# A change to a kernel

A Trainium2 kernel in raw Bass. Each change is traced through the code before it is run; then its result is given, and at the end why.

## The inputs

The reference program's inputs, by name, type and shape:

~~~text
L0_attn_x: float32 [16, 512, 256]
L0_attn_Wr: float32 [256, 256]
L0_attn_Wk: float32 [256, 256]
L0_attn_Wv: float32 [256, 256]
L0_attn_Wo: float32 [256, 256]
L0_attn_W1: float32 [1024, 256]
L0_attn_b1: float32 [1024]
L0_attn_W2: float32 [256, 1024]
L0_attn_b2: float32 [256]
L0_attn_ln1_g: float32 [256]
L0_attn_ln1_b: float32 [256]
L0_attn_ln2_g: float32 [256]
L0_attn_ln2_b: float32 [256]
L0_ffn_We: float32 [8, 256, 256]
L0_ffn_be: float32 [8, 256]
L0_ffn_Wg: float32 [256, 8]
L0_ffn_bg: float32 [8]
~~~

## The kernel

This version passes the check below. Parts that the changes do not touch are left out, as marked.

~~~python
import itertools
from contextlib import ExitStack
import concourse.bass as bass
from concourse import mybir
F32 = mybir.dt.float32
F32R = mybir.dt.float32r
U32 = mybir.dt.uint32
ALU = mybir.AluOpType
ACT = mybir.ActivationFunctionType
P = 128
B, T, D, F, E = 16, 512, 256, 1024, 8
STEPS = 16
N = STEPS * B
CHUNKS = T // STEPS
TILES = N // P
DK = D // P
FK = F // P
# ... lines 18 to 25 left out
COL_H2 = COL_H1 + FK * B
# ... lines 27 to 29 left out
LAG_Y = 1
LAG_S = 3
LAG_Z = 5
LAG_M = 6
LAG_F = 7
LIF_BEATS = CHUNKS + 4
FIRST_STEADY = LAG_F
LAST_FULL = CHUNKS - 1 + LAG_Y
LAST_BEAT = CHUNKS - 1 + LAG_F
FIRST_TAIL = CHUNKS + LAG_S
C_B1, C_B2, C_G1, C_BE1 = 0, FK, FK + DK, FK + 2 * DK
C_BG = C_BE1 + DK
C_IOTA = C_BG + TILES * E
C_ID = C_IOTA + E
C_G2 = C_ID + P
C_BE2 = C_G2 + D
C_BEXP = C_BE2 + TILES * D
C_ALL = C_BEXP + D
PIECE = DK * D
PIECE0 = DK * (D + E)
W1_PIECES = DK * F // PIECE
W2_PIECES = FK * D // PIECE
PIECES = W1_PIECES + W2_PIECES + E
RAW_SLOTS = 6
WARM = 5
BRIDGE = 14
BRIDGE_ATTN, BRIDGE_T, BRIDGE_W1 = 46, 4, 8
BRIDGE_Y = 12
TERM_SLOTS = E - 2
ROW_HH, ROW_LH, ROW_HL = 0, 32, 64
STACK = ROW_HL + E
STEADY = dict(y=(0, 1, 2, 3, 4), y_low=5, z_sum=5, spikes_h1=(), fin_sum=5,
              gate=(6, 7, 8, 9, 10, 11, 12, 13, 14, 15, 17, 19), add_e0=(18, 22),
              ln1_sum=8, ln1_stats=(9, 9), ln1_aggr=10, ln1_norm=12, x1_low=19,
# ... lines 64 to 83 stand in the diff
        self.k = k
    @property
    def edge(self):
        return self.k < FIRST_STEADY or self.k > LAST_FULL
    @property
    def split_y(self):
        return self.k >= FIRST_STEADY and self.has(LAG_RKV)
    @property
    def late(self):
        return self.k > LAST_FULL
    @property
    def ahead(self):
        return self.late and Beat(self.k - 1).late and self.has(LAG_S)
    @property
    def tail(self):
        return self.k >= FIRST_TAIL
    @property
    def last_m(self):
        return self.k == LAST_BEAT - LAG_F + LAG_M
    @property
    def early(self):
        return self.k < FIRST_STEADY
    @property
    def dve_spikes(self):
        return FK if self.edge else 0
    def value(self, per, lag, add=0):
        return per * (self.k - lag) + add
    def has(self, lag):
        return 0 <= self.k - lag < CHUNKS + (lag == LAG_X)
    def lif(self):
        return 0 <= self.k < LIF_BEATS
    def chunk(self, lag):
        return self.value(1, lag)
    def slot(self, lag, slots):
        return (self.k - lag) % slots
    def fills(self, add=0):
        done = lambda lag: min(max(self.k - lag, 0), CHUNKS)
        return 3 * done(LAG_RKV) + 4 * done(LAG_Y) + done(LAG_S) + add
    def w2_fills(self):
        return self.fills(-4 if Beat(self.k - 1).has(LAG_Y) else 0)
    def loads(self, lag, slots):
        return 16 * ((self.k - lag) // slots + 1)
def some(n):
    return n > 0
def build(nc, x_T, x_tok, w_rkv, w_o, w_1, w_2, w_e0, w_e, consts, out):
    with ExitStack() as ctx:
        def sb(name, shape, dt=F32):
            return ctx.enter_context(nc.sbuf_tensor(name, shape, dt))
        def sem(name):
            return ctx.enter_context(nc.semaphore(name))
# ... lines 134 to 138 left out
        w2_hi, w2_lo = sb("w2_hi", [P, FK * D], F32R), sb("w2_lo", [P, FK * D], F32R)
# ... lines 140 to 151 left out
        xa = sb("xa", [P, TILES, D])
# ... lines 153 to 156 left out
        x1n = sb("x1n", [P, TILES, D])
        x1 = sb("x1", [P, 4, DK, N])
        x1_hi, x1_lo = sb("x1_hi", [P, DK, N], F32R), sb("x1_lo", [P, DK, N], F32R)
        s1 = sb("s1", [P, FK, N], F32R)
# ... lines 161 to 166 left out
        odd_sum = sb("odd_sum", [P, 2, TILES, D])
        acc = sb("acc", [P, 2, TILES, D])
        res = sb("res", [P, TILES, D])
# ... lines 170 to 176 left out
        gate = sb("gate", [P, 2, TILES, E])
        gate_parts = sb("gate_parts", [P, TILES, STACK], F32R)
        gate_T = sb("gate_T", [STACK, TILES, P], F32R)
        stats = [sb(f"stats{i}", [P, TILES, 6]) for i in range(4)]
        mv = [sb(f"mv{i}", [P, TILES, 2]) for i in range(4)]
        veps = [sb(f"veps{i}", [P, TILES]) for i in range(4)]
        shift = [sb(f"shift{i}", [P, TILES]) for i in range(4)]
        rstd = [sb(f"rstd{i}", [P, TILES]) for i in range(4)]
        ps_proj = ctx.enter_context(nc.psum_tensor("ps_proj", [P, 2, 2, N], F32))
        ps_attn = ctx.enter_context(nc.psum_tensor("ps_attn", [P, 2, 256], F32))
        ps_zx = ctx.enter_context(nc.psum_tensor("ps_zx", [P, 2, 256], F32))
        ps_e0 = ctx.enter_context(nc.psum_tensor("ps_e0", [P, TILES, 512], F32))
        ps_e = ctx.enter_context(nc.psum_tensor("ps_e", [P, 2, TILES, D], F32))
        consts_loaded = sem("consts_loaded")
        wrkv_loaded = [sem(f"wrkv_loaded{f}") for f in range(3)]
        wrkv_hi_ready, wrkv_lo_ready = sem("wrkv_hi_ready"), sem("wrkv_lo_ready")
        x_hi_ready, x_lo_ready = sem("x_hi_ready"), sem("x_lo_ready")
        xt_lowered = sem("xt_lowered")
        bias_hi_ready, bias_lo_ready = sem("bias_hi_ready"), sem("bias_lo_ready")
        wo_loaded, wo_hi_ready, wo_lo_ready = sem("wo_loaded"), sem("wo_hi_ready"), sem("wo_lo_ready")
        y_hi_ready, y_lo_ready = sem("y_hi_ready"), sem("y_lo_ready")
        raw_loaded = [sem(f"raw_loaded{i}") for i in range(RAW_SLOTS)]
        split_hi, w1_low_ready, low_written = sem("split_hi"), sem("w1_low_ready"), sem("low_written")
# ... lines 200 to 206 stand in the diff
        state_steps = sem("state_steps")
        y_steps, attn_done, ln1_steps = sem("y_steps"), sem("attn_done"), sem("ln1_steps")
        x1n_ready, x1T_done, x1_ready = sem("x1n_ready"), sem("x1T_done"), sem("x1_ready")
        x1_hi_ready, x1_lo_ready = sem("x1_hi_ready"), sem("x1_lo_ready")
        s1_ready = sem("s1_ready")
        z_ready, zT_done, xb_ready = sem("z_ready"), sem("zT_done"), sem("xb_ready")
        ln2_steps, ln3_steps = sem("ln2_steps"), sem("ln3_steps")
        x3T_done, x3_hi_ready, x3_lo_ready = sem("x3T_done"), sem("x3_hi_ready"), sem("x3_lo_ready")
        rstd_ready = [sem(f"rstd_ready{i}") for i in range(4)]
        e0_done, expert_done = sem("e0_done"), sem("expert_done")
        gate_steps, gexp_ready = sem("gate_steps"), sem("gexp_ready")
        gateT_done, gateT_ready, bias_done = sem("gateT_done"), sem("gateT_ready"), sem("bias_done")
        e0_added, term_ready = sem("e0_added"), sem("term_ready")
        first_added, last_added, second_added = sem("first_added"), sem("last_added"), sem("second_added")
        even_added, odd_added = sem("even_added"), sem("odd_added")
        fin_steps, x3_ready, res_ready = sem("fin_steps"), sem("x3_ready"), sem("res_ready")
        Y_STEPS, LN1_STEPS, LN2_STEPS, LN3_STEPS, GATE_STEPS, FIN_STEPS = 2, 6, 8, 5, 15, 7
        ADDED = 16 * (E // 2 - 1)
        GATES_DONE = 13
        def experts_of(fill):
            if fill == E - 2:
                return (E - 1,), range(TILES)
# ... lines 229 to 234 left out
                s = slice(p * PIECE, (p + 1) * PIECE)
                return w_1[:, s], w1_hi[:, s], w1_lo[:, s], PIECE
            p -= W1_PIECES
            if p < W2_PIECES:
                s = slice(p * PIECE, (p + 1) * PIECE)
                return w_2[:, s], w2_hi[:, s], w2_lo[:, s], PIECE
            p -= W2_PIECES
            if p == 0:
                return w_e0, we0_hi[:, :], we0_lo[:, :], PIECE0
            return w_e[p - 1], we_hi[:, p - 1, :], we_lo[:, p - 1, :], PIECE
        def pieces_in(k):
            per = {-2: range(0, 4), -1: range(4, 6), 0: range(6, 9), 1: range(9, 12), 2: range(12, 15), 3: range(15, 16)}
            return per.get(k, range(0))
        def negated(p):
            return p >= W1_PIECES
        def lowered_in(k):
            return [p for p in pieces_in(k - 1) if negated(p)]
        def bias_bank(k):
            return ps_attn if Beat(k).late else ps_zx
        def expert_bank(b, fill):
            if not b.tail:
                return ps_e[:, (b.slot(LAG_M, 2) * (E - 1) + fill) % 2]
            i = ((E - 1) * (b.k - FIRST_TAIL) + fill) % 4
# ... lines 258 to 264 stand in the diff
        block = ctx.enter_context(nc.Block())
        @block.sync
        def _(sp):
            def load_xt(b):
                if some(b.value(1, LAG_X + 1)):
                    sp.wait_ge(x_lo_ready, b.value(1, LAG_X + 1))
                s = b.slot(LAG_X, 2)
                sp.dma_start(xt[:, s], x_T[b.chunk(LAG_X)]).then_inc(xt_loaded[s], 16)
            def beat(b):
                if b.has(LAG_X) and b.k != LAG_X + 1:
                    load_xt(b)
                if b.k == LAG_X:
                    for f in range(3):
                        sp.dma_start(wrkv_raw[:, f, :], w_rkv[f]).then_inc(wrkv_loaded[f], 16)
                for p in pieces_in(b.k):
                    src, _, _, n = pieces_of(p)
                    if p >= RAW_SLOTS and not negated(p - RAW_SLOTS):
                        sp.wait_ge(w1_low_ready, p - RAW_SLOTS + 1)
                    if p >= RAW_SLOTS and negated(p - RAW_SLOTS):
                        sp.wait_ge(low_written, p - RAW_SLOTS - W1_PIECES + 1)
                    sp.dma_start(term[:, p % RAW_SLOTS, 0:n], src).then_inc(raw_loaded[p % RAW_SLOTS], 16)
                if b.k == LAG_X:
                    load_xt(Beat(LAG_X + 1))
                    sp.dma_start(cst[:], consts).then_inc(consts_loaded, 16)
                    sp.dma_start(wo[:], w_o).then_inc(wo_loaded, 16)
                if b.has(LAG_Y - 1):
                    if some(b.value(LN1_STEPS, LAG_Y, 1)):
                        sp.wait_ge(ln1_steps, b.value(LN1_STEPS, LAG_Y, 1))
                    sp.dma_start(xa[:], x_tok[b.chunk(LAG_Y - 1)]).then_inc(xa_loaded, 16)
                if b.has(LAG_Z - 1):
                    if some(b.value(LN2_STEPS, LAG_Z, LN2_STEPS)):
# ... lines 296 to 300 left out
        def _(pe):
# ... lines 302 to 309 left out
            def proj_bank(b, fill):
                if some(b.fills(fill - 1)):
# ... lines 312 to 327 left out
            def attn(b):
                pe.wait_ge(y_steps, b.value(Y_STEPS, LAG_Y, Y_STEPS))
                if some(b.value(DK, LAG_Y)):
                    pe.wait_ge(x1_ready, b.value(DK, LAG_Y))
                if some(b.value(1, LAG_M)):
# ... lines 333 to 353 left out
            def x1_T(b):
                pe.wait_ge(x1n_ready, b.value(1, LAG_Y, 1))
                transpose4(ps_attn, lambda k, j: x1n[:, j, k * P:(k + 1) * P], x1T_done)
# ... lines 357 to 359 left out
            def w2(b, fill):
                bank = proj_bank(b, fill)
                pe.wait_ge(s1_ready, b.value(FK, LAG_S, FK))
                for e in range(DK):
                    for ft in range(FK):
                        for part, wp in enumerate((w2_hi, w2_lo)):
                            c = ft * D + e * P
                            mm = pe.matmul(ps_proj[:, bank, e, :], wp[:, c:c + P], s1[:, ft, :],
                                           start=(ft == 0 and part == 0), stop=(ft == FK - 1 and part == 1))
# ... lines 369 to 393 left out
            def expert0(b):
                pe.wait_ge(x3_lo_ready, b.value(1, LAG_M, 1))
                if some(b.value(2, LAG_M)):
# ... lines 397 to 402 left out
            def expert(b, fill):
                if b.tail and (b.k > FIRST_TAIL or fill > 1):
                    if b.k == FIRST_TAIL and fill < 4:
                        pe.wait_ge(proj_read, b.fills())
                    elif b.last_m and fill == E - 2:
# ... lines 408 to 410 left out
                elif some(b.value(E - 1, LAG_M, fill - 1)):
# ... lines 412 to 420 left out
            def gates_T(b):
                pe.wait_ge(gate_steps, b.value(GATE_STEPS, LAG_M, GATE_STEPS))
                if Beat(b.k - 1).late:
                    pe.wait_ge(fin_steps, b.value(FIN_STEPS, LAG_F, 1))
# ... lines 425 to 436 left out
            def z_T(b):
                pe.wait_ge(z_ready, b.value(2, LAG_Z, 2))
                if Beat(b.k - 1).late:
                    pe.wait_ge(x3_lo_ready, b.value(1, LAG_Z))
                elif b.has(LAG_F):
                    pe.wait_ge(fin_steps, b.value(FIN_STEPS, LAG_F, 1))
# ... lines 443 to 450 left out
            def tail(b):
# ... lines 452 to 466 left out
                after = Beat(b.k + 1)
# ... lines 468 to 470 left out
            def beat(b):
                edge = b.edge
                if b.tail:
                    if b.has(LAG_M):
                        tail(b)
                    return
                if b.k == LAG_S + 1:
                    pe.wait_ge(x1_ready, b.value(DK, LAG_Y))
                    bridge(ps_attn[:, 0, :], BRIDGE_Y)
                if b.has(LAG_Z) and edge and b.k < FIRST_STEADY:
                    z_T(b)
                if b.has(LAG_M) and b.k > LAG_M and not Beat(b.k - 1).late:
                    expert0(b)
                if b.has(LAG_Z) and edge and b.k > FIRST_STEADY:
                    z_T(b)
                if b.has(LAG_RKV) and not edge:
# ... lines 487 to 494 left out
                if b.has(LAG_Z) and not edge:
                    z_T(b)
                fill = 0
                if b.has(LAG_RKV):
                    for f in range(3):
                        if f == 2 or edge:
# ... lines 501 to 506 left out
                if b.has(LAG_Y) and b.early:
# ... lines 508 to 510 left out
                if b.has(LAG_S) and b.ahead:
                    for part in (0, 1):
                        expert(b, part)
                if b.has(LAG_S):
                    if b.k == LAG_S:
# ... lines 516 to 518 left out
                if b.has(LAG_M) and not b.early and not b.ahead:
                    expert(b, 0)
                if b.has(LAG_Y) and not b.early:
                    x1_T(b)
                if b.has(LAG_M) and not b.early:
                    for part in ((2,) if b.ahead else (1, 2)):
                        expert(b, part)
                if b.has(LAG_Y):
# ... lines 527 to 529 left out
                    if b.has(LAG_Z) and b.early:
                        x3_T(b)
                    w1(b, fill, (2, 3))
                if b.k == LAG_M - 1:
                    pe.wait_ge(low_written, PIECES - W1_PIECES)
                    expert0(Beat(LAG_M))
                    for part in (0, 1):
                        expert(Beat(LAG_M), part)
                if b.has(LAG_M):
                    for part in ((2, 3) if b.early else (3,)):
                        expert(b, part)
                if b.has(LAG_Z) and not b.early and not b.late:
                    x3_T(b)
                if b.has(LAG_M):
# ... lines 544 to 548 left out
                    after = Beat(b.k + 1)
                    if b.late and not after.tail:
                        expert0(after)
                    biases(b)
                    if b.late and after.tail:
# ... lines 554 to 558 left out
        def _(act):
# ... lines 560 to 576 left out
            def read_x1(b):
                slot = b.slot(LAG_Y, 4)
                if b.has(LAG_M) and not b.early:
                    read_expert(b, 0)
                act.wait_ge(x1T_done, b.value(1, LAG_Y, 1))
                if some(b.value(2, LAG_Y + 4, 2)):
                    act.wait_ge(z_ready, b.value(2, LAG_Y + 4, 2))
                if some(b.fills()):
# ... lines 585 to 590 left out
            def read_expert(b, fill):
                act.wait_ge(expert_done, b.value(E - 1, LAG_M, fill + 1))
                experts, tiles = experts_of(fill)
                bank = expert_bank(b, fill)
                for e in experts:
                    if e == 1:
                        if some(b.value(FIN_STEPS, LAG_M + 1)):
                            act.wait_ge(fin_steps, b.value(FIN_STEPS, LAG_M + 1))
                    elif some(b.value(ADDED, LAG_M + 1, 16 * (e // 2))):
                        act.wait_ge(odd_added if e % 2 else even_added, b.value(ADDED, LAG_M + 1, 16 * (e // 2)))
                if fill == 0:
                    act.wait_ge(gate_steps, b.value(GATE_STEPS, LAG_M, GATES_DONE))
                for e in experts:
                    for j in tiles:
                        dst = odd_sum[:, b.slot(LAG_M, 2), j, :] if e == 1 else term[:, e - 2, j * D:(j + 1) * D]
                        src = bank[:, e - experts[0] if len(experts) == 2 else j, :]
                        last = nc.scalar.activation(dst, src, ACT.Identity,
                                                    scale=gate[:, b.slot(LAG_M, 2), j, e:e + 1])
                last.then_inc(term_ready, 1)
# ... lines 610 to 622 left out
            def read_x3(b):
                act.wait_ge(x3T_done, b.value(1, LAG_Z, 1))
                if some(b.value(E - 1, LAG_Z + 2, E - 1)):
# ... lines 626 to 631 left out
            def high_y(b):
                if some(b.value(1, LAG_Y)):
                    act.wait_ge(attn_done, b.value(1, LAG_Y))
                copy(y_hi[:], y).then_inc(y_hi_ready, 1)
            def weight_low(p):
                _, _, lo, n = pieces_of(p)
                act.wait_ge(raw_lowered[p % RAW_SLOTS], 16 * ((p - W1_PIECES) // RAW_SLOTS + 1))
                negative(lo, term[:, p % RAW_SLOTS, 0:n]).then_inc(low_written, 1)
            def norm_x1(b):
                act.wait_ge(ln1_steps, b.value(LN1_STEPS, LAG_Y, LN1_STEPS))
                normalised(0, x1n, x1n).then_inc(x1n_ready, 1)
            def norm_x3(b):
                act.wait_ge(ln3_steps, b.value(LN3_STEPS, LAG_Z, LN3_STEPS))
                if b.has(LAG_M):
                    act.wait_ge(e0_added, b.value(2, LAG_M, 2))
                if some(b.value(1, LAG_Z)):
                    act.wait_ge(x3T_done, b.value(1, LAG_Z))
                normalised(2, x3, w).then_inc(x3_ready, 1)
            def weigh(b):
                act.wait_ge(gate_steps, b.value(GATE_STEPS, LAG_M, 7))
                nc.scalar.activation(gexp[:], gdiff[:], ACT.Exp).then_inc(gexp_ready, 1)
            def turned_gates(b):
                act.wait_ge(gateT_done, b.value(1, LAG_M, 1))
                if some(b.value(1, LAG_M)):
                    act.wait_ge(bias_done, b.value(1, LAG_M))
                copy(gate_T[:], ps_attn[0:STACK, :, 0:P]).then_inc(gateT_ready, 1)
            def leave(b):
# ... lines 659 to 680 stand in the diff
                    leave(b)
            def beat(b):
                if b.tail:
                    tail(b)
                    return
                if b.k == LAG_M:
                    act.wait_ge(low_written, PIECES - W1_PIECES)
                fill = 0
                if b.split_y:
                    act.wait_ge(y_steps, b.value(Y_STEPS, LAG_Y, Y_STEPS))
                    high_y(b)
                if b.has(LAG_RKV):
                    if b.has(LAG_Y):
                        act.wait_ge(y_steps, b.value(Y_STEPS, LAG_Y, Y_STEPS))
                    for f in range(3):
                        to_lif(b, f, 2 * f * B, 2, None)
                        if b.has(LAG_Y) and b.early and f == (0 if b.k == LAG_Y else 1):
                            norm_x1(b)
                        if b.k == LAG_RKV and f < 2:
                            for p in pieces_in(LAG_X)[1 + 2 * f:3 + 2 * f]:
                                weight_high(p)
                    fill += 3
                if b.has(LAG_M):
# ... lines 704 to 708 left out
                if b.has(LAG_Y) and not b.early:
                    norm_x1(b)
                if b.has(LAG_Y) and b.early and b.k > LAG_Y:
# ... lines 712 to 714 left out
                if b.has(LAG_M) and b.early:
                    for part in (0, 1):
                        read_expert(b, part)
                if b.ahead:
                    for part in (0, 1):
                        read_expert(b, part)
                if b.has(LAG_S):
# ... lines 722 to 725 left out
                if b.has(LAG_Z) and b.early:
                    norm_x3(b)
                if b.has(LAG_Y) and not b.early:
                    read_x1(b)
                elif b.has(LAG_M) and not b.early and not b.ahead:
                    read_expert(b, 0)
                if b.has(LAG_M) and not b.early and not b.ahead:
                    read_expert(b, 1)
                if b.has(LAG_Y):
                    if b.has(LAG_S):
                        act.wait_ge(s1_ready, b.value(FK, LAG_S, FK))
# ... lines 737 to 740 left out
                if b.has(LAG_Z) and b.early:
                    read_x3(b)
                if b.has(LAG_M) and not b.early:
                    read_expert(b, 2)
# ... lines 745 to 748 left out
                if b.has(LAG_Z) and not b.early:
# ... lines 750 to 752 left out
                if b.has(LAG_M):
                    for part in ((2, 3) if b.early else (3,)):
                        read_expert(b, part)
# ... lines 756 to 758 left out
                    act.wait_ge(wo_loaded, 16)
                    copy(wo_hi[:], wo[:]).then_inc(wo_hi_ready, 1)
                    act.wait_ge(consts_loaded, 16)
                    negative(bias_stack[:], bias_raw).then_inc(bias_hi_ready, 1)
                if b.has(LAG_Z) and not b.early and not b.late:
                    read_x3(b)
                if b.has(LAG_M):
                    turned_gates(b)
                if b.k == LAG_X:
                    split_x(b)
                    for f in range(3):
                        act.wait_ge(wrkv_loaded[f], 16)
                        negative(wrkv_hi[:, f, :], wrkv_raw[:, f, :]).then_inc(wrkv_hi_ready, 1)
                if not b.has(LAG_Y):
                    for p in pieces_in(b.k)[:1 if b.k == LAG_X else E]:
                        weight_high(p)
                if b.has(LAG_X) and b.k > LAG_X + 1:
                    low_x(b)
                if b.has(LAG_M):
                    for part in (4, 5, 6):
                        read_expert(b, part)
                        if part == 4 and b.has(LAG_Z) and b.late:
                            read_x3(b)
# ... lines 782 to 788 stand in the diff
            def spikes_view(slot, tile, tiles):
                return U[:, slot, :, tile * B:(tile + tiles) * B]
            def lif_part(b, c0, c1):
                s = b.k % 2
                done = lif
                before = b.value(2 * STEPS, 0)
                def membrane(t):
                    if some(before + 2 * t):
                        dve.wait_ge(done, before + 2 * t)
                    v.scalar_tensor_tensor(out=U[:, s, t, c0:c1], in0=V[:, c0:c1], scalar=0.5,
                                           in1=U[:, s, t, c0:c1], op0=ALU.mult, op1=ALU.add).then_inc(done, 1)
                def reset(t):
                    dve.wait_ge(done, before + 2 * t + 1)
                    u = U[:, s, t, c0:c1]
                    v.scalar_tensor_tensor(out=V[:, c0:c1], in0=u, scalar=THRESHOLD, in1=u,
                                           op0=ALU.is_lt, op1=ALU.mult).then_inc(done, 1)
                return membrane, reset
            def after(sem_, per, lag, b, n):
                dve.wait_ge(sem_, b.value(per, lag, n))
            def z_sum(b, k):
                if k == 0:
                    if some(b.value(1, LAG_Z)):
                        dve.wait_ge(zT_done, b.value(1, LAG_Z))
# ... lines 812 to 817 left out
            def state_step(b, n):
                batch, part = divmod(n, 2 + BATCH)
                steps = slice(BATCH * batch, BATCH * (batch + 1))
                if some(b.value(STATE_STEPS, 0, n)):
# ... lines 822 to 827 left out
                elif part == 1:
# ... lines 829 to 831 left out
                else:
                    t = BATCH * batch + part - 2
                    if t == 0 and some(b.value(Y_STEPS, LAG_Y, Y_STEPS)):
# ... lines 835 to 838 left out
            def state_in_lif(b, slot):
                if not 0 <= b.k < CHUNKS:
# ... lines 841 to 844 left out
                elif slot >= 7 and batch < STEPS // BATCH - 1 and part < 2 + BATCH:
                    state_step(b, (2 + BATCH) * batch + part)
            def y_stage(b, step):
                if step < STATE_TAIL:
                    state_step(Beat(b.k - LAG_Y), STATE_STEPS - STATE_TAIL + step)
                    return
                after(state_steps, STATE_STEPS, LAG_Y, b, STATE_STEPS)
                if some(b.value(1, LAG_Y)):
# ... lines 853 to 868 left out
            def ln1_sum(b):
                dve.wait_ge(attn_done, b.value(1, LAG_Y, 1))
                dve.wait_ge(xa_loaded, b.value(16, LAG_Y, 16))
                if some(b.value(1, LAG_Y)):
                    dve.wait_ge(x1T_done, b.value(1, LAG_Y))
                v.tensor_tensor(x1n[:], xa[:], ps_attn[:], ALU.add).then_inc(ln1_steps, 1)
            def ln2_scale(b, j):
                if j == 0 and some(b.value(1, LAG_Z)):
# ... lines 877 to 882 left out
            def x1_low(b):
                dve.wait_ge(x1_ready, b.value(DK, LAG_Y, DK))
                dve.wait_ge(x1_hi_ready, b.value(DK, LAG_Y, DK))
                if some(b.fills()):
# ... lines 887 to 889 left out
            def x3_low(b):
                dve.wait_ge(x3_hi_ready, b.value(1, LAG_Z, 1))
                s = b.slot(LAG_Z, 2)
                if some(b.value(E - 1, LAG_Z + 2, E - 1)):
# ... lines 894 to 896 left out
            def gate_stage(b, step):
# ... lines 898 to 911 left out
                if step == 3:
                    chain(5)
                    v.tensor_copy(top_atf[:], top_at[:, :, 0:2]).then_inc(gate_steps, 1)
                    if some(b.value(1, LAG_M)):
# ... lines 916 to 937 left out
                if step == 9:
                    chain(12)
                    if some(b.value(E - 1, LAG_M + 2, E - 1)):
# ... lines 941 to 943 left out
                if step == 10:
                    chain(GATES_DONE)
                    if some(b.value(1, LAG_M)):
# ... lines 947 to 954 left out
            def add_e0(b, j):
                if j == 0:
                    dve.wait_ge(gate_steps, b.value(GATE_STEPS, LAG_M, GATES_DONE))
                    if some(b.value(FIN_STEPS, LAG_M + 1)):
                        dve.wait_ge(fin_steps, b.value(FIN_STEPS, LAG_M + 1))
                v.scalar_tensor_tensor(out=acc[:, b.slot(LAG_M, 2), j, :], in0=ps_e0[:, j, 0:D],
                                       scalar=gate[:, b.slot(LAG_M, 2), j, 0:1], in1=x3[:, j, :],
                                       op0=ALU.mult, op1=ALU.add).then_inc(e0_added, 1)
            def add_expert(b, fill):
# ... lines 964 to 966 left out
                total = acc[:, b.slot(LAG_M, 2)]
# ... lines 968 to 971 left out
                if fill == E - 2:
                    for j in tiles:
                        v.scalar_tensor_tensor(out=res_of(Beat(b.k + 1))[:, j, :], in0=bank[:, j, :],
                                               scalar=gate[:, b.slot(LAG_M, 2), j, experts[0]:experts[0] + 1],
                                               in1=total[:, j, :], op0=ALU.mult, op1=ALU.add).then_inc(fin_steps, 1)
                    return
                j, = tiles
                for n, e in enumerate(experts):
                    if n > 0:
                        dve.wait_ge(first_added, fill - 1)
                    op = v.scalar_tensor_tensor(out=total[:, j, :], in0=bank[:, n, :],
                                                scalar=gate[:, b.slot(LAG_M, 2), j, e:e + 1], in1=total[:, j, :],
                                                op0=ALU.mult, op1=ALU.add)
                    if n == 0:
                        op.then_inc(first_added, 1)
                op.then_inc(last_added, 1)
            def fin_stage(b, step):
                chain = lambda n: after(fin_steps, FIN_STEPS, LAG_F, b, n)
                if step == 0:
                    dve.wait_ge(bias_done, b.value(1, LAG_F, 1))
                    dve.wait_ge(term_ready, b.value(E - 1, LAG_F, E - 1))
                    last_term = term[:, E - 3, 0:PIECE].rearrange("p (j d) -> p j d", j=TILES)
                    v.tensor_tensor(last_term, last_term, bias_bank(b.k - 1)[:], ALU.add).then_inc(fin_steps, 1)
# ... lines 995 to 1003 stand in the diff
                        if b.k == LAST_BEAT or j == 0:
                            chain(2 if b.k < LAST_BEAT else j + 1)
                        bn_stats(3, j, res_of(b)[:, j, :], fin_steps)
                if step == 3:
                    if b.k == LAST_BEAT:
                        dve.wait_ge(res_ready, b.value(1, LAG_F))
                    bn_aggr(b, 3, fin_steps, FIN_STEPS, LAG_F, 4)
                if step == 4:
                    mean_shift(b, 3, fin_steps, LAG_F)
            def split_w1(b, slot):
                if slot >= 0 and slot % 8 == 5 and slot // 8 < len(pieces_in(b.k - 1)):
                    p = pieces_in(b.k - 1)[slot // 8]
                    if not negated(p):
                        _, hi, lo, n = pieces_of(p)
                        dve.wait_ge(split_hi, p + 1)
                        v.tensor_tensor(lo, term[:, p % RAW_SLOTS, 0:n], hi.bitcast(F32),
                                        ALU.subtract).then_inc(w1_low_ready, 1)
            def x_low_second():
                dve.wait_ge(x_hi_ready, 2)
                v.scalar_tensor_tensor(out=x_lo[:], in0=xt[:, 1], scalar=-1.0, in1=x_hi[:].bitcast(F32),
                                       op0=ALU.mult, op1=ALU.subtract).then_inc(x_lo_ready, 1)
            def bias_low():
# ... lines 1026 to 1029 left out
            def next_sum(b):
                dve.wait_ge(lif, b.value(2 * STEPS, 0, 2 * STEPS))
                z_sum(Beat(b.k + 1), 0)
                z_sum(Beat(b.k + 1), 1)
            def tail(b):
# ... lines 1035 to 1039 left out
                if b.k == FIRST_TAIL:
# ... lines 1041 to 1054 left out
                if b.k > FIRST_TAIL:
                    fin_stage(Beat(b.k - 1), 4)
# ... lines 1057 to 1080 left out
                x3_low(b)
                if Beat(b.k + 1).has(LAG_Z):
# ... lines 1083 to 1088 left out
            def last_experts(b):
# ... lines 1090 to 1093 left out
                add_e0(b, 1)
                gate_stage(b, 10)
                gate_stage(b, 11)
                for fill in (2, 3):
                    add_expert(b, fill)
                fin_stage(b, 1)
                fin_stage(b, 2)
                add_expert(b, 4)
                fin_stage(b, 3)
                total = acc[:, b.slot(LAG_M, 2)]
                dve.wait_ge(second_added, 16)
                dve.wait_ge(last_added, 3)
                v.tensor_tensor(total, total, odd_sum[:, b.slot(LAG_M, 2)], ALU.add).then_inc(last_added, 1)
                add_expert(b, 5)
                fin_stage(b, 4)
                dve.wait_ge(bias_done, b.value(1, LAG_M, 1))
                dve.wait_ge(last_added, 5)
                v.tensor_tensor(total, total, bias_bank(b.k)[:], ALU.add).then_inc(last_added, 1)
                add_expert(b, 6)
            def side(b, slot):
                split_w1(b, slot)
                if b.k == 0 and slot == 2:
                    x_low_second()
# ... lines 1117 to 1123 stand in the diff
                        z_sum(b, 1)
                if b.has(LAG_Y):
                    for step in range(5):
                        if slot == at["y"][step]:
                            y_stage(b, step)
                if b.split_y and slot == at["y_low"]:
                    dve.wait_ge(y_hi_ready, b.k - FIRST_STEADY + 1)
                    v.tensor_tensor(y_lo[:], y, y_hi[:].bitcast(F32), ALU.subtract).then_inc(y_lo_ready, 1)
                if b.k == LAG_S and slot == STEPS:
                    dve.wait_ge(wo_hi_ready, 1)
                    v.tensor_tensor(wo_lo[:], wo[:], wo_hi[:].bitcast(F32), ALU.subtract).then_inc(wo_lo_ready, 1)
                if b.has(LAG_S) and b.dve_spikes:
                    for ft in range(FK):
                        if slot == at["spikes_h1"][ft]:
                            spikes_h1(b, ft)
                if b.has(LAG_F) and slot == (at["fin_sum"] if not b.late or Beat(b.k - 1).late else -1):
                    fin_stage(b, 0)
                if b.has(LAG_Z):
                    for j in range(TILES):
                        if slot == at["ln2_stats"][j]:
                            if j == 0:
                                dve.wait_ge(zT_done, b.value(1, LAG_Z, 1))
                            bn_stats(1, j, ps_zx[:, j, :], ln2_steps)
                    if slot == at["ln2_aggr"]:
                        bn_aggr(b, 1, ln2_steps, LN2_STEPS, LAG_Z, 2)
                if b.has(LAG_Y):
                    if slot == at["ln1_sum"]:
                        ln1_sum(b)
                    for j in range(TILES):
                        if slot == at["ln1_stats"][j]:
                            if j == 0:
                                after(ln1_steps, LN1_STEPS, LAG_Y, b, 1)
                            bn_stats(0, j, x1n[:, j, :], ln1_steps)
                    if slot == at["ln1_aggr"]:
                        bn_aggr(b, 0, ln1_steps, LN1_STEPS, LAG_Y, 3)
                    if slot == at["ln1_norm"]:
                        mean_shift(b, 0, ln1_steps, LAG_Y)
                if b.has(LAG_M):
                    for step in range(12):
                        if slot == at["gate"][step]:
                            gate_stage(b, step)
                if b.has(LAG_Y) and slot == X1_LOW.get(b.k, at["x1_low"]):
                    x1_low(b)
                if b.has(LAG_Z):
                    for j in range(TILES):
                        if slot == at["ln2_scale"][j]:
# ... lines 1170 to 1172 left out
                    if slot == at["ln2_add"]:
# ... lines 1174 to 1178 left out
                    if slot == at["ln3_stats"]:
# ... lines 1180 to 1182 left out
                    if slot == at["ln3_aggr"]:
                        bn_aggr(b, 2, ln3_steps, LN3_STEPS, LAG_Z, 2)
                if b.has(LAG_M):
                    for j in range(TILES):
                        if slot == at["add_e0"][j]:
                            add_e0(b, j)
                if b.has(LAG_Z) and slot == at["ln3_shift"]:
                    mean_shift(b, 2, ln3_steps, LAG_Z)
                if b.has(LAG_F):
                    if slot == at["fin_add"]:
                        fin_stage(b, 1)
                    if slot == at["fin_stats"]:
                        fin_stage(b, 2)
                    if slot == at["fin_aggr"]:
                        fin_stage(b, 3)
                if b.has(LAG_Z) and slot == at["x3_low"]:
                    x3_low(b)
                if slot == 2 * STEPS - 1 and Beat(b.k + 1).tail:
                    next_sum(b)
                if b.has(LAG_F) and slot == at["fin_shift"]:
                    fin_stage(b, 4)
            def lif_columns(b):
                has = [0 <= b.k - lag < CHUNKS for lag in (0, 2, 4)]
                edges = [0, COL_H1, COL_H2, COLS]
                return edges[has.index(True)], edges[3 - has[::-1].index(True)]
            def spikes_h1(b, ft):
                if ft == 0 and some(b.w2_fills()):
# ... lines 1210 to 1213 left out
            def beat(b):
                if 0 < b.k <= LIF_BEATS:
                    dve.wait_ge(lif, b.value(2 * STEPS, 0))
                if b.has(LAG_Z) and b.tail:
                    tail(b)
# ... lines 1219 to 1222 left out
                if b.k == LAST_BEAT:
# ... lines 1224 to 1227 left out
                if b.lif():
                    c0, c1 = lif_columns(b)
                    if some(b.fills()):
# ... lines 1231 to 1254 left out
        def _(pool):
# ... lines 1256 to 1261 left out
            def spikes_h1(b, part):
                if part == 0:
                    if some(b.value(2 * STEPS, 0)):
                        pool.wait_ge(lif, b.value(2 * STEPS, 0))
                    if some(b.w2_fills()):
# ... lines 1267 to 1282 left out
            def add_even(b, lag, e):
# ... lines 1284 to 1286 left out
                if some(b.value(ADDED, lag, 16 * (e // 2 - 1))):
                    pool.wait_ge(even_added, b.value(ADDED, lag, 16 * (e // 2 - 1)))
                g.dma_start(acc[:, b.slot(lag, 2)].rearrange("p j d -> p (j d)"), term[:, e - 2, 0:PIECE],
                            accum_op=ALU.add).then_inc(even_added, 16)
            def add_odd(b, lag, e):
                pool.wait_ge(term_ready, b.value(E - 1, lag, term_fills(e)))
                if some(b.value(ADDED, lag, 16 * (e // 2 - 1))):
# ... lines 1294 to 1296 left out
                g.dma_start(odd_sum[:, b.slot(lag, 2)].rearrange("p j d -> p (j d)"), term[:, e - 2, 0:PIECE],
                            accum_op=ALU.add).then_inc(odd_added, 16)
            def add_bias(b):
                pool.wait_ge(xb_loaded, b.value(16, LAG_Z, 16))
                g.dma_start(xb[:], x_tok[b.chunk(LAG_Z)], accum_op=ALU.add).then_inc(xb_ready, 16)
            def beat(b):
                has_y, has_z, has_m, has_f = (b.has(lag) for lag in (LAG_Y, LAG_Z, LAG_M, LAG_F))
                if b.tail:
                    tail(b)
                    return
                if b.has(LAG_S):
                    for part in range((FK - b.dve_spikes) // 2):
                        spikes_h1(b, part)
                if has_z and b.late and not Beat(b.k - 1).late:
                    add_bias(b)
                if has_f:
                    add_even(b, LAG_F, 4)
                    add_odd(b, LAG_F, 5)
                if has_z and not b.late:
                    add_bias(b)
                if has_z and b.early:
# ... lines 1318 to 1322 left out
                if has_f:
                    add_even(b, LAG_F, 6)
                if has_z and not b.early and not b.late:
                    reciprocal_std(b, 1, ln2_steps, LN2_STEPS, LAG_Z, 4)
                if has_f:
                    add_odd(b, LAG_F, 7)
# ... lines 1329 to 1334 left out
                if b.late and Beat(b.k + 1).has(LAG_Z):
                    add_bias(Beat(b.k + 1))
                if has_f:
                    reciprocal_std(b, 3, fin_steps, FIN_STEPS, LAG_F, 6)
                if has_m:
                    add_odd(b, LAG_M, 3)
                if Beat(b.k + 1).tail:
                    add_even(b, LAG_M, 4)
                    add_odd(b, LAG_M, 5)
                for p in lowered_in(b.k + 1):
                    lower_weight(p)
            def tail(b):
                if b.has(LAG_Z):
                    reciprocal_std(b, 1, ln2_steps, LN2_STEPS, LAG_Z, 4)
                if b.k < LAST_BEAT:
                    add_even(b, LAG_F, 6)
                    add_odd(b, LAG_F, 7)
                if b.last_m:
                    pool.wait_ge(term_ready, b.value(E - 1, LAG_M, 2))
                    g.dma_start(odd_sum[:, b.slot(LAG_M, 2)].rearrange("p j d -> p (j d)"), term[:, 0, 0:PIECE],
                                accum_op=ALU.add).then_inc(second_added, 16)
                if b.has(LAG_Z):
                    reciprocal_std(b, 2, ln3_steps, LN3_STEPS, LAG_Z, 4)
                    add_even(b, LAG_M, 2)
                    if Beat(b.k + 1).has(LAG_Z):
                        add_bias(Beat(b.k + 1))
                if b.has(LAG_Z):
                    add_odd(b, LAG_M, 3)
# ... lines 1363 to 1368 stand in the diff
            g.memset(neg_half[:], -0.5).then_inc(pool_set, 1)
            pool.wait_ge(pool_set, 1)
            run_beats(beat)
def kernel(**inputs):
    import numpy as np
    import concourse.bacc as bacc
    from concourse.bass_utils import run_bass_kernel_spmd
    a = {k: np.asarray(v) for k, v in inputs.items()}
    x = a["L0_attn_x"]
    by_time = x.transpose(1, 0, 2).reshape(CHUNKS, N, D)
    col = lambda v, n: v.reshape(n, P).T
    wide = lambda v: np.broadcast_to(v.reshape(1, -1), (P, v.size))
    k_first = lambda m: m.reshape(m.shape[0] // P, P, m.shape[1]).transpose(1, 0, 2)
    we = a["L0_ffn_We"]
    bias_rows = np.zeros((P, D), np.float32)
    for row in (ROW_HH, ROW_LH, ROW_HL):
        bias_rows[row:row + E] = a["L0_ffn_be"]
    consts = np.concatenate([
        col(a["L0_attn_b1"], FK), col(a["L0_attn_b2"], DK), col(a["L0_attn_ln1_g"], DK),
        col(a["L0_attn_ln1_b"], DK), wide(a["L0_ffn_bg"]), wide(a["L0_ffn_bg"]),
        wide(np.arange(E, dtype=np.float32)), np.eye(P, dtype=np.float32),
        wide(a["L0_attn_ln2_g"]), wide(a["L0_attn_ln2_b"]), wide(a["L0_attn_ln2_b"]), bias_rows], axis=1)
    arrays = {
        "x_T": np.concatenate([by_time.transpose(0, 2, 1).reshape(CHUNKS, DK, P, N).transpose(0, 2, 1, 3),
                               np.zeros((1, P, DK, N), np.float32)]),
        "x_tok": by_time.reshape(CHUNKS, TILES, P, D).transpose(0, 2, 1, 3),
# ... lines 1395 to 1397 left out
        "w_2": k_first(a["L0_attn_W2"].T).reshape(P, FK * D),
# ... lines 1399 to 1407 left out
    out = nc.dram_tensor("out", (CHUNKS, P, TILES, D), F32, kind="ExternalOutput").ap()
# ... lines 1409 to 1412 left out
~~~

## The check

Each version is built for the chip and then run in the instruction-level simulator with its race detector on. The run must end, and the outputs must be finite and agree with the reference within bounds. A version can fail by a data race, a semaphore race, a deadlock, NaN or inf, wrong values, a read of memory that it has not written, or a refusal by the build. The simulator fills memory that was never written with NaN and refuses most reads of bytes that still belong to an earlier tile. The race detector takes semaphore waits and drains, with what follows from them, as order. Queue order serves between TensorE's matmuls and transposes, except in the row-tile case below; on another engine it does not order a compute instruction's write after an earlier compute instruction's read, whatever the distance. It also counts as data races, when nothing orders them, two engines on one PSUM bank and 32-partition quadrant, reads included; two matmuls from different row tiles of one tiling mode into one bank and quadrant; and two Pool instructions in which different Q7 cores both read or both write the same 16 partitions, the cores being counted from each operand's start partition. A wait on an engine's compute instruction covers its earlier compute instructions. Most reads of SBUF or PSUM bytes last written under another tensor's name are refused, padding included.

## Change 1, to the kernel above

~~~diff
--- before.py
+++ after.py
@@ -64,20 +64,21 @@
               ln2_stats=(11, 12), ln2_aggr=13, ln2_scale=(16, 17), ln2_add=19,
               ln3_stats=20, ln3_aggr=21, ln3_shift=24, x3_low=30,
               fin_add=24, fin_stats=25, fin_aggr=26, fin_shift=29)
-FILL = dict(z_sum=-1, y=(-1,) * 5, spikes_h1=(0, 1, 2, 3, 3, 5, 6, 8), fin_sum=-1,
+FILL = dict(z_sum=-1, y=(-1,) * 5, spikes_h1=(-1,) * FK, fin_sum=-1,
             gate=(4, 5, 6, 7, 8, 10, 10, 11, 11, 12, 24, 26), add_e0=(13, 14),
-            ln1_sum=4, ln1_stats=(5, 6), ln1_aggr=7, ln1_norm=10, x1_low=17,
+            ln1_sum=1, ln1_stats=(2, 3), ln1_aggr=4, ln1_norm=7, x1_low=17,
             ln2_stats=(0, 0), ln2_aggr=1, ln2_scale=(5, 6), ln2_add=9,
             ln3_stats=10, ln3_aggr=11, ln3_shift=15, x3_low=28,
             fin_add=24, fin_stats=25, fin_aggr=26, fin_shift=31)
+FILL_S = dict(FILL, spikes_h1=(0, 1, 2, 3, 3, 5, 6, 8), ln1_sum=4, ln1_stats=(5, 6), ln1_aggr=7, ln1_norm=10)
 FIRST_Y = dict(FILL, ln1_sum=6, ln1_stats=(7, 8), ln1_aggr=9, ln1_norm=13)
-X1_LOW = {1: 23, 2: 18, 3: 21, 4: 21, 6: 17}
+X1_LOW = {1: 23, 3: 19, 4: 21, 6: 15}
 DRAIN = dict(z_sum=-1, y=(-1,) * 5, spikes_h1=(-1,) * FK, fin_sum=9,
              gate=(-1, -1, -1, -1, 0, 1, 2, 3, 4, 4, 6, 7), add_e0=(11, 12),
              ln1_sum=-1, ln1_stats=(-1, -1), ln1_aggr=-1, ln1_norm=4, x1_low=-1,
              ln2_stats=(0, 1), ln2_aggr=2, ln2_scale=(3, 5), ln2_add=8,
-             ln3_stats=9, ln3_aggr=10, ln3_shift=14, x3_low=23,
-             fin_add=17, fin_stats=18, fin_aggr=19, fin_shift=31)
+             ln3_stats=9, ln3_aggr=10, ln3_shift=16, x3_low=25,
+             fin_add=20, fin_stats=21, fin_aggr=22, fin_shift=31)
 LAST_S = dict(DRAIN, ln3_shift=18, fin_add=22, fin_stats=23, fin_aggr=24, x3_low=26)
 class Beat:
     def __init__(self, k):
@@ -200,7 +201,7 @@
         raw_lowered = [sem(f"raw_lowered{i}") for i in range(RAW_SLOTS)]
         xt_loaded = [sem("xt_loaded0"), sem("xt_loaded1")]
         xa_loaded, xb_loaded = sem("xa_loaded"), sem("xb_loaded")
-        out_stored = sem("out_stored")
+        out_stored, tail_stored = sem("out_stored"), sem("tail_stored")
         vec_set, pool_set = sem("vec_set"), sem("pool_set")
         proj_filled, proj_read = sem("proj_filled"), sem("proj_read")
         lif = sem("lif")
@@ -258,7 +259,7 @@
             first = (FIRST_TAIL - LAG_M) * (E - 1) % 2
             return ps_e[:, (first + i) % 2] if i < 2 else ps_proj[:, i - 2]
         def res_of(b):
-            return x1n if b.k == LAST_BEAT else res
+            return x1n if b.k == LAST_BEAT else xa if b.k == FIRST_TAIL else res
         def run_beats(beat):
             for k in range(LAG_X, LAST_BEAT + 1):
                 beat(Beat(k))
@@ -659,22 +660,23 @@
                 act.wait_ge(fin_steps, b.value(FIN_STEPS, LAG_F, FIN_STEPS))
                 normalised(3, res_of(b), res_of(b)).then_inc(res_ready, 1)
                 act.wait_ge(res_ready, b.value(1, LAG_F, 1))
-                act.dma_start(out[b.chunk(LAG_F)], res_of(b)[:]).then_inc(out_stored, 16)
+                act.dma_start(out[b.chunk(LAG_F)], res_of(b)[:]).then_inc(tail_stored if b.tail else out_stored, 16)
             def tail(b):
                 if b.has(LAG_M):
                     weigh(b)
                     for part in (0, 1):
                         read_expert(b, part)
-                if b.k == FIRST_TAIL + 1:
-                    leave(Beat(FIRST_TAIL))
                 if b.has(LAG_Z):
-                    for part in (2, 3, 4):
+                    for part in (2, 3):
                         read_expert(b, part)
                     norm_x3(b)
                 if b.has(LAG_M):
                     turned_gates(b)
                 if b.has(LAG_Z):
+                    read_expert(b, 4)
                     read_x3(b)
+                    if b.k == FIRST_TAIL + 1:
+                        leave(Beat(FIRST_TAIL))
                     for part in (5, 6):
                         read_expert(b, part)
                 if b.k > FIRST_TAIL:
@@ -782,7 +784,8 @@
                 if b.has(LAG_F):
                     leave(b)
             run_beats(beat)
-            act.wait_ge(out_stored, 16 * CHUNKS)
+            act.wait_ge(out_stored, 16 * (FIRST_TAIL - LAG_F))
+            act.wait_ge(tail_stored, 16 * (CHUNKS - FIRST_TAIL + LAG_F))
         @block.vector
         def _(dve):
             v = nc.vector
@@ -995,9 +998,12 @@
                 if step == 1:
                     dve.wait_ge(even_added, b.value(ADDED, LAG_F, ADDED))
                     dve.wait_ge(odd_added, b.value(ADDED, LAG_F, ADDED))
-                    if some(b.value(16, LAG_F)):
-                        dve.wait_ge(out_stored, b.value(16, LAG_F))
-                    v.tensor_tensor(res[:], acc[:, b.slot(LAG_F, 2)], odd_sum[:, b.slot(LAG_F, 2)],
+                    stored = b.value(16, LAG_F, -16 if b.k == FIRST_TAIL + 1 else 0)
+                    if b.k > FIRST_TAIL + 1:
+                        dve.wait_ge(tail_stored, 16 * (b.k - FIRST_TAIL))
+                    elif some(stored):
+                        dve.wait_ge(out_stored, stored)
+                    v.tensor_tensor(res_of(b)[:], acc[:, b.slot(LAG_F, 2)], odd_sum[:, b.slot(LAG_F, 2)],
                                     ALU.add).then_inc(fin_steps, 1)
                 if step == 2:
                     for j in range(TILES):
@@ -1117,7 +1123,7 @@
                 if b.k == LAG_Y + 1 and slot == 2 * STEPS - 1:
                     bias_low()
                 state_in_lif(b, slot)
-                at = STEADY if not b.edge else FIRST_Y if b.k == LAG_Y else FILL if b.early else LAST_S if Beat(b.k + 1).tail else DRAIN
+                at = STEADY if not b.edge else FIRST_Y if b.k == LAG_Y else FILL_S if b.k == LAG_S + 1 else FILL if b.early else LAST_S if Beat(b.k + 1).tail else DRAIN
                 if b.has(LAG_Z):
                     if slot == at["z_sum"]:
                         z_sum(b, 0)
@@ -1363,6 +1369,8 @@
                     add_even(b, LAG_M, 4)
                 if b.k == FIRST_TAIL:
                     add_odd(b, LAG_M, 5)
+                if b.k > FIRST_TAIL:
+                    pool.wait_ge(res_ready, b.value(1, LAG_F))
                 reciprocal_std(b, 3, fin_steps, FIN_STEPS, LAG_F, 6)
                 if b.has(LAG_Z) and b.k > FIRST_TAIL:
                     add_odd(b, LAG_M, 5)
~~~

### Trace

1. The diff, in order.
 - FILL: `spikes_h1` goes to slot -1 and the ln1 slots move from 4..10 to 1..7. FILL_S keeps the old values. X1_LOW loses beat 2, and beats 3 and 6 move to 19 and 15.
 - DRAIN: `ln3_shift` 16, `x3_low` 25, fin 20..22.
 - `tail_stored`: a new semaphore.
 - `res_of`: Beat 35 now maps to `xa`.
 - ACT: `leave` picks its semaphore. In the tail, `read_expert(b, 4)` and `leave(Beat(FIRST_TAIL))` move later. The final waits are split.
 - DVE `fin_stage` step 1: new store waits, and its output goes to `res_of(b)`.
 - `side`: beat 4 selects FILL_S.
 - Pool tail: a `res_ready` wait before `reciprocal_std(b, 3, ...)`.

2. Numbers. CHUNKS = 32, FIRST_STEADY = 7, LAST_FULL = 32, FIRST_TAIL = 35, LAST_BEAT = 38, last_m is 37. FILL serves beats below 7 other than 1 (FIRST_Y) and 4 (FILL_S). DRAIN serves 33; LAST_S serves 34 and overrides every DRAIN entry that moved.

3. Spikes at slot -1, beats 3, 5, 6. Is U complete? `beat` first runs `dve.wait_ge(lif, b.value(2 * STEPS, 0))`, which is 96 at beat 3, so the previous beat's membranes are done. `z_sum` and `y` already use slot -1, so that slot is visited. For s1, the first spike waits on `w2_fills()`: at beat 3 that is 3*3 + 4*2 + 0 - 4 = 13, the fills through the previous beat's rkv; at beat 6 it is 18 + 20 + 3 - 4 = 37, which includes w2 of beat 5. PE issues those without anything from the new beat, so no cycle arises. The count per beat is still FK, which `w2` and ACT expect.

4. Does anything lose order because `s1_ready` formerly covered ln1_sum at slot 4? The reader at issue is DVE's `v.tensor_tensor(x1n[:], xa[:], ps_attn[:], ALU.add)`. The next PE write to that bank seen in the early order is `x1_T`, which waits `x1n_ready`; ACT's norm_x1 before it waits `b.value(LN1_STEPS, LAG_Y, LN1_STEPS)`. That covers the read without the spikes. Some bridge lines are left out.

5. ln1 at slot 1: can DVE stall for ever on `attn_done`? PE's attn waits for `y_steps` (DVE slot -1), x1_ready of the previous beat and left-out waits. At beats 5 and 6 PE first runs z_T, which needs z_ready from z_sum at slot -1. In slot 1 `ln2_aggr` stands ahead of `ln1_sum` in `side`, and the ln2 scales at 5 and 6 stay ahead of `ln1_norm` at 7. The old slots let Pool serve index 1 before index 0 and required index 0 before index 2; both still hold (aggregations at 1, 4, 11). No cycle.

6. x1_low at 15 in beat 6 now precedes ln3_shift in the same slot. ACT must reach read_x1 first. The visible ACT order is norm_x1 (ln1 steps, slot 7), then left-out lines, one of which may need a gate step at about slot 10 or 11, then read_x1, ahead of norm_x3. Nothing visible there needs slot 15. Beats 2 and 3 have no gate or ln2 work; wo_lo at slot 16 of beat 3 stays before 19.

7. DRAIN at beat 33: the order is add_e0 at 12, ln3_shift 16, fin 20, 21, 22, x3_low 25, fin_shift 31. Previously it was 12, 14, 17..19, 23, 31. The same sequence, so only pacing moves.

8. Who writes and reads `xa` before Beat 35 uses it? SP's loads run while `b.has(LAG_Y - 1)`, so through beat 31. The last ln1_sum is beat 32; it waits `xa_loaded`, and its completion is waited on through `ln1_steps` by DVE before bn_stats. The beat-35 write therefore follows both. The shape `[P, TILES, D]` equals that of res, and the bytes are read under the name that wrote them: step 1, bn_stats and `normalised` all use `res_of`.

9. Store semaphores. Beats 7..34 add 28*16 = 448 to out_stored; beats 35..38 add 64 to tail_stored, and `leave(Beat(35))` also sees `b.tail` true. The final waits are 16*28 = 448 and 16*(32 - 35 + 7) = 64. Step 1 at 35 waits 448; at 36 it waits 16*29 - 16 = 448, so res is free after the store of 34. At 37 it waits tail_stored 32, the stores of 35 and 36. Can another increment reach 32? The store of 37 follows this very step through fin_steps, so only those two sum to 32. The Trainium skill's DMA page says only the full total shows that shared increments have landed; both waits ask for full totals.

10. Delayed leave(35): could rstd[3] or shift[3] be overwritten before ACT reads them? Step 1 of beat 36 no longer waits for that store. Pool's new wait at 36 is `res_ready` at 29, the leaves of beats 7..35, before writing rstd[3]. The DVE shift for 36 depends on that reciprocal; mean_shift's body is left out. At 37 the wait is 30 and at 38 it is 31. Beat 35 has no such wait, but its step 1 waited for the store of 34. stats[3] is DVE's own scratch.

11. Does that wait close a cycle? ACT at 36: weigh, reads 0..3, norm_x3, turned_gates, read 4, read_x3, leave(35), reads 5 and 6, leave(36). norm_x3 needs e0_added and ln3; Pool's index 2 reciprocal comes before its new wait. leave(35) needs fin_steps 7*28 + 7 = 203, given by `fin_stage(Beat(b.k - 1), 4)` in DVE's tail(36), with its reciprocal from Pool's tail(35), which has no new wait. Before the wait, add_even for 4 at most needs read 3 if fills run in expert pairs; even a later fill would need only ACT work free of this wait. At 37 res_ready 30 needs leave(36), which stands in ACT before tail(37). At 38 leave(37) is likewise earlier. No loop.

12. Read 4 after turned_gates and before read_x3: with four banks, fills 4 to 6 reuse the banks of fills 0 to 2, all read earlier. Among PE's fills, fill 1 of the next beat takes the bank of fill 4 and needs read 4. Where PE places it against gates_T and x3_T is in left-out lines; the printed `after = Beat(b.k + 1)` stands near the end of tail. read_expert 4 itself waits on the previous beat's additions, the last of which Pool issues at the start of its tail.

13. Weighing: no race, loose count or cycle appears. The riskiest new access is rstd[3] and shift[3] under the late leave(35), closed by `pool.wait_ge(res_ready, b.value(1, LAG_F))`; the reuse of xa is closed by the ln1 chain. The residual doubt is the hidden PE tail and bridge lines. The forecast is a pass.

Verdict before the run: it passes the check (chance of passing: 82 in 100).

### Result

The version passed the check. It also gave the right result on a Trainium2 chip.

## Why change 1 passed

A near version failed with a data race:

~~~text
RaceCondition: Single-core race (core 0)
WRITE(rstd3) without proper synchronization with prior op READ(rstd3) which is Activation instruction #1402, but this WRITE is only synchronized with Activation instructions through #1395.
Prior Instruction I-10933 : ACT Activation wait:S[fin_steps]>=203 out=[dt.float32@xa_set:[[512, 128], [1, 256]]] in=[dt.float32@xa_set:[[512, 128], [1, 256]], dt.float32@shift3_set:[[2, 128], [1, 1]], dt.float32@rstd3_set:[[2, 128], [1, 1]], 0] func=ActivationFunctionType.Identity 
[cut]
~~~

From that version to this one:

~~~diff
--- before.py
+++ after.py
@@ -202,5 +202,5 @@
         xt_loaded = [sem("xt_loaded0"), sem("xt_loaded1")]
         xa_loaded, xb_loaded = sem("xa_loaded"), sem("xb_loaded")
-        out_stored = sem("out_stored")
+        out_stored, tail_stored = sem("out_stored"), sem("tail_stored")
         vec_set, pool_set = sem("vec_set"), sem("pool_set")
         proj_filled, proj_read = sem("proj_filled"), sem("proj_read")
@@ -661,5 +661,5 @@
                 normalised(3, res_of(b), res_of(b)).then_inc(res_ready, 1)
                 act.wait_ge(res_ready, b.value(1, LAG_F, 1))
-                act.dma_start(out[b.chunk(LAG_F)], res_of(b)[:]).then_inc(out_stored, 16)
+                act.dma_start(out[b.chunk(LAG_F)], res_of(b)[:]).then_inc(tail_stored if b.tail else out_stored, 16)
             def tail(b):
                 if b.has(LAG_M):
@@ -785,5 +785,6 @@
                     leave(b)
             run_beats(beat)
-            act.wait_ge(out_stored, 16 * CHUNKS)
+            act.wait_ge(out_stored, 16 * (FIRST_TAIL - LAG_F))
+            act.wait_ge(tail_stored, 16 * (CHUNKS - FIRST_TAIL + LAG_F))
         @block.vector
         def _(dve):
@@ -998,6 +999,8 @@
                     dve.wait_ge(even_added, b.value(ADDED, LAG_F, ADDED))
                     dve.wait_ge(odd_added, b.value(ADDED, LAG_F, ADDED))
-                    stored = b.value(16, LAG_F, -16 if b.k in (FIRST_TAIL, FIRST_TAIL + 1) else 0)
-                    if some(stored):
+                    stored = b.value(16, LAG_F, -16 if b.k == FIRST_TAIL + 1 else 0)
+                    if b.k > FIRST_TAIL + 1:
+                        dve.wait_ge(tail_stored, 16 * (b.k - FIRST_TAIL))
+                    elif some(stored):
                         dve.wait_ge(out_stored, stored)
                     v.tensor_tensor(res_of(b)[:], acc[:, b.slot(LAG_F, 2)], odd_sum[:, b.slot(LAG_F, 2)],
@@ -1367,4 +1370,6 @@
                 if b.k == FIRST_TAIL:
                     add_odd(b, LAG_M, 5)
+                if b.k > FIRST_TAIL:
+                    pool.wait_ge(res_ready, b.value(1, LAG_F))
                 reciprocal_std(b, 3, fin_steps, FIN_STEPS, LAG_F, 6)
                 if b.has(LAG_Z) and b.k > FIRST_TAIL:
~~~

The tightest place is `rstd[3]` in beat 36. ACT now runs `leave(Beat(FIRST_TAIL))` after `read_x3(b)`, while DVE's step 1 waits only for `out_stored` 448, the stores of beats 7 to 34. Pool's `reciprocal_std(b, 3, ...)` could then overwrite `rstd[3]` before ACT has read it. The line that prevents this is `pool.wait_ge(res_ready, b.value(1, LAG_F))`: in beat 36 it asks for 29, the leaves of beats 7 to 35.

The near version lacks that line. Its message names an ACT read of rstd3 that waits `fin_steps` 203 = 7*28 + 7 and writes `xa`: `leave` of beat 35. The writer is likely Pool's beat-36 reciprocal. It is ordered only through Activation #1395, likely read 3, which `add_even(b, LAG_M, 4)` awaits; the read is #1402.

Before the change two things protected it. Step 1 waited for 464, which includes beat 35's store. `leave` also stood ahead of reads 2 to 4, so Pool's `term_ready` waits covered it.

The rule is the check's: semaphore waits give order, and a wait on an engine's compute instruction covers its earlier compute instructions, not its later ones. The separate `tail_stored` keeps counts of different stores apart; this message does not show that fault.

The trace in hindsight. The forecast was right. Step 10 decided it: it asked whether the late leave lets `rstd[3]` be overwritten and closed this with the `res_ready` wait at 29, the line whose absence gave the near version's race. Step 11 rightly found no cycle through that wait. Step 3's counts 13 and 37 take `LAG_RKV` as 0, a left-out value. `pieces_in` begins at beat -2, and the lif lags 0, 2 and 4 follow w1 (lag 1) and w2 (lag 3) by one beat, so the value is likely -1, which gives 16 and 40; the step's conclusion, fills through the previous beat's rkv, is unchanged. Step 6's place for `read_x1` in beat 6 and its "about slot 10 or 11", step 11's expert pairs, and step 12's PE order rest on left-out lines or a guess; `mean_shift` in step 10 is also hidden. The pass settles those doubts for this build: no race or deadlock was found.

To carry over. When a change delays a reader or loosens a store wait, list every buffer that the old wait or the old position protected indirectly, here the per-row scale `rstd[3]` and `shift[3]` as well as the result buffer, and find for each a wait that covers the moved reader, or give that reader another buffer, as `xa` is here for the result.
